# A change to a kernel

A Trainium2 kernel in raw Bass. Each change is traced through the code before it is run; then its result is given, and at the end why.

## The inputs

From the reference program:

~~~python
kernel_name = 'mk_metaformer_d1_conv_nchw256_r4_8d0fac'
~~~

The reference program's inputs, by name, type and shape:

~~~text
x: float32 [4, 64, 16, 16]
L0_conv_w_off: float32 [27, 64, 3, 3]
L0_conv_b_off: float32 [27]
L0_conv_w_dcn: float32 [64, 64, 3, 3]
L0_ffn_Wg: float32 [64, 8]
L0_ffn_bg: float32 [8]
L0_ffn_W1: float32 [8, 64, 256]
L0_ffn_b1: float32 [8, 256]
L0_ffn_W2: float32 [8, 256, 64]
L0_ffn_b2: float32 [8, 64]
~~~

## The kernel

This version passes the check below.

~~~python
from contextlib import ExitStack
import concourse.bass as bass
from concourse import mybir
F32 = mybir.dt.float32
F32R = mybir.dt.float32r
I32 = mybir.dt.int32
U32 = mybir.dt.uint32
ACT = mybir.ActivationFunctionType
ALU = mybir.AluOpType
P = 128
NB, C, H, W = 4, 64, 16, 16
HW = H * W
NT = HW // P
KS = 3
TAPS = KS * KS
OM = 3 * TAPS
OMG = 32
O = 64
E, HID = 8, 256
HC = HID // P
PAIRS = E // 2
ST = HW // P
RPT = P // W
HP, WP = H + 2, W + 2
GROUP = 3
UNITS = TAPS // GROUP
SLOTS = NB * TAPS
HALVES = NB // 2
HT = 2 * HW
V_PIECES = [(0, 5), (5, 4)]
LN_C_EPS, LN_T_EPS = 1e-6, 1e-5
DIRECT, HAT_RING = 2, 3
AT_RING, A_RING, H_RING = 3, 9, 3
WARM = 9
SECOND = 32
GATE_ROWS = SECOND + 2 * E
PE_ORDER = (
    "xnT0 early4 conv0 xnT1 omT0 V0.0 conv1 V1.1 xnT2 omT1 V0.1 conv2 T0 xnT3 T1 omT2 T2 V2.0 conv3 M0 T3 hT2.0 T4 hT2.1 T5 omT3 T6 T7 "
    "V1.0 T8 M1 T9 M2 T10 hT3.0 T11 T12 oT0 T13 hT3.1 T14 M3 T15 M4 T16 xT0 T17 V2.1 M5 V3.0 oT1 M6 M7 xT1 V3.1 H0.0.0 gate0 M8 "
    "H0.0.1 H0.1.0 M9 H0.1.1 oT2 wdT0 H0.2.0 M10 sp0.1 sp0.0 O0.0 M11 H0.2.1 oT3 H0.3.0 O0.1 xT2 xT3 H0.3.1 gate1 O0.2 H1.0.0 "
    "H1.0.1 O0.3 H1.1.0 H1.1.1 wdT1 H1.2.0 H1.2.1 O1.0 H1.3.0 sp1.0 O1.1 sp1.1 H1.3.1 O1.2 O1.3.0 O1.3.1 F0 Fa1.0 Fa1.1 F1.0 F1.1 "
).split()
ACT_ORDER = (
    "xpl0 xfl0 om0 xpl1 xfl1 vs0.0 abs0 tanhm0 om1 vs1.1 xpl2 xfl2 om2 vs0.1 E0 abs1 E2 xpl3 E1 abs2 tanhm2 om3 xfl3 vs2.0 E3 "
    "hs2.0 E4 hs2.1 tanhm1 E8 abs3 tanhm3 E10 E11 hs3.0 hs3.1 E15 xs0 E16 E17 vs2.1 osv1 selr0 xs1 vs3.1 g0.0.0.0 g0.0.0.1 osv2 "
    "tanhd0 g0.0.1.0 g0.0.1.1 g0.1.0.0 g0.1.0.1 g0.1.1.0 g0.1.1.1 wts0 g0.2.0.0 g0.2.0.1 ss0.0 osv3 g0.2.1.0 g0.2.1.1 g0.3.0.0 "
    "g0.3.0.1 xs2 xs3 g0.3.1.0 g0.3.1.1 tanhd1 g1.0.0.0 g1.0.0.1 g1.0.1.0 g1.0.1.1 g1.1.0.0 g1.1.0.1 g1.1.1.0 g1.1.1.1 g1.2.0.0 "
    "wts1 g1.2.0.1 g1.2.1.0 g1.2.1.1 g1.3.0.0 g1.3.0.1 g1.3.1.0 g1.3.1.1 "
).split()
DVE_ORDER = (
    "stats0 sums0 xn0 stats1 xpu0 xn1 base0 xpu1 pos0 dist0 xn2 xn3 relu0 haty0 xpu2 pos1 first0 first1 dist1 first2 xpu3 relu1 "
    "pos2 pr1.0 dist2 pr1.1 relu2 haty2 pr2.0 pr2.1 E5 haty1 pos3 E6 dist3 pr3.0 E7 pr3.1 relu3 pr4.0 E9 haty3 pr4.1 osv0 pr5.0 "
    "E12 vs1.0 E13 pr5.1 E14 st0 lna0 pd6 pd7 st1 vs3.0 lna1 pd8 top0 pd9 idx0 wd0 pd10 st2 pd11 ss0.1 lna2 st3 tmp0.0 lna3 "
    "tmp0.1 top1 tmp0.2 idx1 wd1 tmp0.3 ss1.0 tmp1.0 ss1.1 tmp1.1 tmp1.2 tmp1.3.0 tmp1.3.1 fin0 fin1.0 fin1.1 "
).split()
POOL_ORDER = (
    "rstd0 rstd1 dw3 rstdt0 sel0 rstdt1 rstdt2 rstdt3 ya0.0 ya0.1 ya0.2 ya0.3 ya1.0 ya1.1 ya1.2 "
).split()
ORDERS = dict(PE=PE_ORDER, ACT=ACT_ORDER, DVE=DVE_ORDER, POOL=POOL_ORDER)
HOMES = {
    'p': (
        "xnT0 xnT1 xnT2 xnT3 hT2.0 omT3 oT0 oT1 xT1 oT2 xT2 Fa1.0 F1.0 "
    ),
    'c': (
        "conv0 omT0 conv1 omT1 conv2 omT2 conv3 hT2.1 hT3.0 hT3.1 xT0 wdT0 oT3 xT3 wdT1 Fa1.1 F1.1 "
    ),
    'h': (
        "V0.0 V1.1 V0.1 V2.0 V1.0 V2.1 V3.0 V3.1 gate0 H0.0.1 H0.1.1 sp0.1 H0.3.0 H0.3.1 H1.0.0 H1.1.0 H1.2.0 H1.3.0 "
        "H1.3.1 "
    ),
    1: (
        "T0 T2 T4 T7 T9 T10 T12 T14 T15 T16 O1.3.1 "
    ),
    0: (
        "T1 T3 T5 T6 T8 T11 T13 T17 "
    ),
    'o': (
        "O0.1 O0.2 O0.3 O1.0 O1.2 F0 "
    ),
    't': (
        "H0.0.0 H0.1.0 H0.2.0 sp0.0 H0.2.1 gate1 H1.0.1 H1.1.1 H1.2.1 sp1.0 sp1.1 "
    ),
    'y': (
        "O0.0 O1.1 O1.3.0 "
    ),
}
BANK = {step: home for home, steps in HOMES.items() for step in steps.split()}
def engine_of(step):
    return next(n for n, order in ORDERS.items() if step in order)
def upto(step):
    order = ORDERS[engine_of(step)]
    kind = kind_of(step)
    return sum(kind_of(s) == kind for s in order[:order.index(step) + 1])
def kind_of(step):
    return step.rstrip("0123456789.")
def numbers(step):
    return [int(n) for n in step[len(kind_of(step)):].split(".")]
def metaformer_kernel(nc, x_tok, x_ch, w_off, b_off, w_dcn, wg, bg, w1, b1, w2, b2, out):
    ctx = ExitStack()
    with ctx:
        def sb(name, shape, dt=F32):
            return ctx.enter_context(nc.sbuf_tensor(name, shape, dt))
        def ps(name, n=512):
            return ctx.enter_context(nc.psum_tensor(name, [P, n], F32))
        def sem(name):
            return ctx.enter_context(nc.semaphore(name))
        xt = sb("xt", [P, NB * NT, C])
        xc = sb("xc", [P, HALVES, HW])
        woff = sb("woff", [P, 2 * KS, OMG])
        wdcn = sb("wdcn", [P, TAPS, O])
        w1_sb = sb("w1_sb", [P, PAIRS, HID])
        w2_sb = sb("w2_sb", [P, E, HC, O])
        wg_sb = sb("wg_sb", [P, E])
        boff_bc = sb("boff_bc", [P, OM])
        bg_bc = sb("bg_bc", [P, E])
        b1_col = sb("b1_col", [P, E * HC])
        b2_col = sb("b2_col", [P, PAIRS])
        ident = sb("ident", [P, P])
        fold = sb("fold", [P, O])
        omsum = sb("omsum", [P, OMG])
        sel = sb("sel", [GATE_ROWS, PAIRS, 2 * O], F32R)
        grid = sb("grid", [P, W])
        eight = sb("eight", [P, E])
        power = sb("power", [P, NB * NT])
        pidx = sb("pidx", [P, 1], I32)
        prow_i = sb("prow_i", [P, 1], I32)
        pcol_i = sb("pcol_i", [P, 1], I32)
        prow = sb("prow", [P, 1])
        pcol = sb("pcol", [P, 1])
        tapyx = sb("tapyx", [P, 2 * TAPS])
        base = sb("base", [P, NT, OM])
        st1 = sb("st1", [P, NB * NT, 6])
        mv1 = sb("mv1", [P, NB * NT, 2])
        ve1 = sb("ve1", [P, NB * NT])
        rs1 = sb("rs1", [P, NB * NT])
        xn = sb("xn", [P, NB * NT, 2, C])
        xpad = sb("xpad", [P, NB, HP, WP])
        xflat = sb("xflat", [P, NB, HW])
        om_sb = sb("om_sb", [P, 2, HW])
        pos = sb("pos", [P, NB, NT, OM])
        tanh_m = sb("tanh_m", [P, NB, NT, TAPS])
        dist = sb("dist", [P, NT, 2 * TAPS, W])
        hats = sb("hats", [P, HAT_RING, NT, 2 * TAPS, W])
        hrow = sb("hrow", [P, 2, HW])
        hrow_last = sb("hrow_last", [W, 2, HW])
        spread_hats = sb("spread_hats", [P, 1 + ST, TAPS, HW])
        at = sb("at", [P, AT_RING, NT, GROUP, HW])
        a_sb = sb("a_sb", [P, A_RING, ST, HW])
        v_sb = sb("v_sb", [P, NB, ST, TAPS, O])
        o_sb = sb("o_sb", [P, NB, HW])
        t1 = sb("t1", [P, NB, NT, C])
        st2 = sb("st2", [P, NB, NT, 6])
        mv2 = sb("mv2", [P, NB, NT, 2])
        ve2 = sb("ve2", [P, NB, NT])
        rs2 = sb("rs2", [P, NB, NT])
        x2s = sb("x2s", [P, NB, HW])
        logit = sb("logit", [P, NB * NT, E])
        top = sb("top", [P, NB * NT, 8])
        topi = sb("topi", [P, NB * NT, 8], U32)
        topf = sb("topf", [P, NB * NT, 2])
        diff = sb("diff", [P, NB * NT])
        tanh_d = sb("tanh_d", [P, NB * NT])
        pw = sb("pw", [P, NB * NT, 2])
        onehot = sb("onehot", [P, NB * NT, 2, E])
        wd = sb("wd", [P, NB * NT, E])
        wd_hl = sb("wd_hl", [P, NB * NT, 3, 2 * E], F32R)
        wt = sb("wt", [GATE_ROWS, HALVES, HT], F32R)
        spread = sb("spread", [P, HALVES, PAIRS, HT])
        sel_f = spread[0:GATE_ROWS, 0, 0, :].rearrange("r (j e o) -> r j e o", j=PAIRS, e=2)
        hid = sb("hid", [P, H_RING, 2, HC, HT])
        tmp = sb("tmp", [P, HALVES, PAIRS, HT])
        ya = sb("ya", [P, HALVES, HT])
        taps_ps = ps("taps_ps", 1024)
        hid_ps = ps("hid_ps", 1024)
        bank_o, bank_y, bank_p, bank_c = ps("bank_o"), ps("bank_y"), ps("bank_p"), ps("bank_c")
        MISC = dict(p=bank_p, c=bank_c, o=bank_o)
        def misc(step):
            return MISC[BANK[step]]
        def t_bank(step):
            return taps_ps[:, BANK[step] * 512:BANK[step] * 512 + 512]
        def y_bank(step):
            return {"y": bank_y, "o": bank_o}[BANK[step]] if BANK[step] in ("y", "o") else t_bank(step)
        def tokens(z):
            return lambda flat: flat.rearrange("p (i t) -> p i t", i=2)[:, :, z * P:(z + 1) * P]
        def two_banks(step):
            return taps_ps if BANK[step] == "t" else hid_ps
        ld_xt0, ld_xt1, ld_xc, ld_woff, ld_wdcn = (sem(n) for n in ("ld_xt0", "ld_xt1", "ld_xc", "ld_woff", "ld_wdcn"))
        ld_w1, ld_w2, ld_wg, ld_boff, ld_bias = (sem(n) for n in ("ld_w1", "ld_w2", "ld_wg", "ld_boff", "ld_bias"))
        pool_const, pool_chain, dve_chain, act_chain = (sem(n) for n in ("pool_const", "pool_chain", "dve_chain", "act_chain"))
        base_ready, fold_ready, omsum_ready, sel_ready, eight_ready, xpad_zeroed = (
            sem(n) for n in ("base_ready", "fold_ready", "omsum_ready", "sel_ready", "eight_ready", "xpad_zeroed"))
        var1, rstd1, xn1_ready, xn1T, xpad_low, xpad_high, xflat_ready = (
            sem(n) for n in ("var1", "rstd1", "xn1_ready", "xn1T", "xpad_low", "xpad_high", "xflat_ready"))
        om_done, om_saved, omT, pos_ready, tanh_done, dist_ready, abs_done, relu_done = (
            sem(n) for n in ("om_done", "om_saved", "omT", "pos_ready", "tanh_done", "dist_ready", "abs_done", "relu_done"))
        v_done = sem("v_done")
        v_saved = dict(ACT=sem("v_saved_act"), DVE=sem("v_saved_dve"))
        xflat_saved = dict(ACT=sem("xflat_act"), DVE=sem("xflat_dve"))
        haty_ready, at_first, at_ready = sem("haty_ready"), sem("at_first"), sem("at_ready")
        hatT, tap_made = sem("hatT"), sem("tap_made")
        hrow_saved = dict(ACT=sem("hrow_act"), DVE=sem("hrow_dve"))
        rows_written = [sem(f"rows_written{b}") for b in range(DIRECT, NB)]
        hats_spread = [sem(f"hats_spread{u}") for u in range(UNITS * DIRECT, UNITS * NB)]
        tap_T, unit_mm = sem("tap_T"), sem("unit_mm")
        tap_saved = dict(ACT=sem("tap_saved_act"), DVE=sem("tap_saved_dve"))
        o_saved = dict(ACT=sem("o_saved_act"), DVE=sem("o_saved_dve"))
        t1T, var2, rstd2, xn2_ready, xn2T, x2s_ready = (sem(n) for n in ("t1T", "var2", "rstd2", "xn2_ready", "xn2T", "x2s_ready"))
        lg_done, diff_ready, logit_ready, index_ready, tanh_d_done, wd_ready, wdT, wt_ready, spread_done = (
            sem(n) for n in ("lg_done", "diff_ready", "logit_ready", "index_ready", "tanh_d_done", "wd_ready", "wdT", "wt_ready", "spread_done"))
        spread_saved = dict(ACT=sem("spread_act"), DVE=sem("spread_dve"))
        h_done, h_ready, y_done, tmp_ready, ya_ready, fold_done, fin_ready, stored = (
            sem(n) for n in ("h_done", "h_ready", "y_done", "tmp_ready", "ya_ready", "fold_done", "fin_ready", "stored"))
        def saved(sems, step):
            return sems[engine_of(step)], upto(step)
        rows = nc.dram_tensor("hat_rows", (NB - DIRECT, 2, W, TAPS, HW), F32).ap()
        def sources(b):
            return xflat[:, b, :] if b < DIRECT else xflat[:, b, :].rearrange("p (s x y) -> p s x y", s=ST, x=W)
        def pixels(b):
            flat = misc(f"xnT{b}")[:, 0:HW]
            return flat if b < DIRECT else flat.rearrange("p (s y x) -> p s x y", s=ST, x=W)
        def write_rows(engine, b):
            i = b - DIRECT
            engine.wait_ge(*saved(hrow_saved, f"hs{b}.0"))
            for c in range(2):
                engine.dma_start(rows[i, c, :, 0:TAPS - 1, :].rearrange("x k t -> k x t"), hrow[:, c, :]).then_inc(rows_written[i], 16)
            engine.wait_ge(*saved(hrow_saved, f"hs{b}.1"))
            engine.dma_start(rows[i, :, :, TAPS - 1, :].rearrange("c x t -> x c t"), hrow_last[:, :, :]).then_inc(rows_written[i], 16)
        block = ctx.enter_context(nc.Block())
        @block.sync
        def _(sp):
            sp.dma_start(xt[:, 0:NT, :], x_tok[:, 0:NT, :]).then_inc(ld_xt0, 16)
            sp.dma_start(xt[:, NT:, :], x_tok[:, NT:, :]).then_inc(ld_xt1, 16)
            sp.dma_start(boff_bc[:, :], b_off.partition_broadcast(P)).then_inc(ld_boff, 16)
            for half in range(2):
                sp.dma_start(wdcn[half * C:(half + 1) * C, :, :], w_dcn).then_inc(ld_wdcn, 16)
            for half in range(2):
                sp.dma_start(wg_sb[half * C:(half + 1) * C, :], wg).then_inc(ld_wg, 16)
            sp.dma_start(bg_bc[:, :], bg.partition_broadcast(P)).then_inc(ld_bias, 16)
            sp.dma_start(b1_col[:, :], b1).then_inc(ld_bias, 16)
            sp.dma_start(b2_col[:, :], b2).then_inc(ld_bias, 16)
            sp.dma_start(w1_sb[:, :, :], w1).then_inc(ld_w1, 16)
            sp.dma_start(w2_sb[:, :, :, :], w2).then_inc(ld_w2, 16)
            sp.dma_start(xc[:, :, :], x_ch).then_inc(ld_xc, 16)
            for b in range(DIRECT, NB):
                i = b - DIRECT
                if b == DIRECT:
                    write_rows(sp, b)
                sp.wait_ge(rows_written[i], 48)
                for g in range(UNITS):
                    u = UNITS * b + g
                    if i > 0:
                        sp.wait_ge(tap_made, upto(f"pd{u - UNITS}"))
                    taps = slice(GROUP * g, GROUP * g + GROUP)
                    flat = rows[i, :, :, taps, :].rearrange("c x k t -> c x (k t)")
                    shape = [W, RPT, GROUP * HW]
                    there = hats_spread[u - UNITS * DIRECT]
                    sp.dma_start(spread_hats[:, 0, taps, :], flat[1].unsqueeze(1).broadcast_to(shape)).then_inc(there, 16)
                    for s in range(ST):
                        down = flat[0, s * RPT:(s + 1) * RPT].unsqueeze(0).broadcast_to(shape)
                        sp.dma_start(spread_hats[:, 1 + s, taps, :], down).then_inc(there, 16)
            sp.wait_ge(fin_ready, upto("fin0"))
            sp.dma_start(out[0:2].rearrange("b c t -> (b c) t"), xc[:, 0, :]).then_inc(stored, 16)
            for z in range(NT):
                part = slice(z * P, (z + 1) * P)
                sp.wait_ge(fin_ready, upto(f"fin1.{z}"))
                sp.dma_start(out[2:4].rearrange("b c t -> (b c) t")[:, part], xc[:, 1, part]).then_inc(stored, 16)
            sp.wait_ge(stored, 16 * (1 + NT))
        @block.gpsimd
        def _(pool):
            def rstd(var, n, src, dst, ready):
                pool.wait_ge(var, n)
                pool.tensor_tensor(dst, src, power[:, 0:src.shape[1]], ALU.pow).then_inc(ready, 1)
            pool.memset(ident[:, :], 0.0).then_inc(pool_const, 1)
            pool.wait_ge(pool_const, 1)
            pool.affine_select(out=ident[:, :], in_=ident[:, :], compare_op=ALU.not_equal, fill=1.0, base=0,
                               pattern=[[-1, P]], channel_multiplier=1).then_inc(pool_const, 1)
            pool.memset(power[:, :], -0.5).then_inc(pool_const, 1)
            pool.iota(pidx[:, :], pattern=[[0, 1]], base=0, channel_multiplier=1).then_inc(pool_const, 1)
            pool.iota(grid[:, :], pattern=[[1, W]], base=0, channel_multiplier=0,
                      allow_small_or_imprecise_dtypes=True).then_inc(pool_const, 1)
            pool.iota(tapyx[:, 0:TAPS], pattern=[[1, KS], [0, KS]], base=-1, channel_multiplier=0,
                      allow_small_or_imprecise_dtypes=True).then_inc(pool_const, 1)
            pool.iota(tapyx[:, TAPS:], pattern=[[0, KS], [1, KS]], base=-1, channel_multiplier=0,
                      allow_small_or_imprecise_dtypes=True).then_inc(pool_const, 1)
            pool.iota(eight[:, :], pattern=[[1, E]], base=0, channel_multiplier=0,
                      allow_small_or_imprecise_dtypes=True).then_inc(eight_ready, 1)
            def make_sel():
                pool.memset(sel_f[:, :, :, :], 0.0).then_inc(pool_chain, 1)
                for i, row in enumerate((0, -E, -SECOND, -SECOND - E)):
                    pool.wait_ge(pool_chain, i + 1)
                    pool.affine_select(out=sel_f[:, :, :, :], in_=sel_f[:, :, :, :], compare_op=ALU.not_equal, fill=1.0,
                                       base=row, pattern=[[-1, PAIRS], [-PAIRS, 2], [0, O]], channel_multiplier=1).then_inc(pool_chain, 1)
            for step in POOL_ORDER:
                kind, n = kind_of(step), numbers(step)
                if kind == "sel":
                    make_sel()
                elif kind == "rstd":
                    first, last = (0, NT) if n[0] == 0 else (NT, NB * NT)
                    pool.wait_ge(pool_const, 3)
                    rstd(var1, n[0] + 1, ve1[:, first:last], rs1[:, first:last], rstd1)
                elif kind == "rstdt":
                    rstd(var2, upto(f"st{n[0]}"), ve2[:, n[0], :], rs2[:, n[0], :], rstd2)
                elif kind == "ya":
                    h, j = n
                    pool.wait_ge(tmp_ready, upto(f"tmp{h}.{j}"))
                    if j == 0:
                        for i in range(2):
                            pool.wait_ge(*saved(o_saved, f"osv{2 * h + i}"))
                        so_far = o_sb[:, 2 * h:2 * h + 2, :].rearrange("p i t -> p (i t)")
                    else:
                        pool.wait_ge(ya_ready, upto(f"ya{h}.{j - 1}"))
                        so_far = ya[:, h, :]
                    pool.tensor_tensor(ya[:, h, :], so_far, tmp[:, h, j, :], ALU.add).then_inc(ya_ready, 1)
                elif kind == "dw":
                    write_rows(pool, b=n[0])
        @block.scalar
        def _(act):
            act.dma_start(woff[:, :, :], w_off).then_inc(ld_woff, 16)
            act.wait_ge(pool_const, 3)
            act.activation(tanh_d[:, 0:1], power[:, 0:1], ACT.Gelu).then_inc(act_chain, 1)
            for step in ACT_ORDER:
                kind, n = kind_of(step), numbers(step)
                b = n[0]
                if kind == "xpl":
                    act.wait_ge(xn1T, upto(f"xnT{b}"))
                    act.wait_ge(xpad_zeroed, 1)
                    act.activation(xpad[0:C, b, 1:1 + H, 1:1 + W],
                                   misc(f"xnT{b}")[0:C, 0:HW].rearrange("p (y x) -> p y x", x=W), ACT.Copy).then_inc(xpad_low, 1)
                elif kind == "xfl":
                    act.wait_ge(xpad_high, upto(f"xpu{b}"))
                    act.activation(sources(b), pixels(b), ACT.Copy).then_inc(xflat_saved["ACT"], 1)
                elif kind == "om":
                    act.wait_ge(om_done, upto(f"conv{b}"))
                    if b >= 2:
                        act.wait_ge(omT, upto(f"omT{b - 2}"))
                    act.activation(om_sb[:, b % 2, :], misc(f"conv{b}")[:, 0:HW], ACT.Copy).then_inc(om_saved, 1)
                elif kind == "tanhm":
                    act.wait_ge(pos_ready, upto(f"pos{b}"))
                    act.activation(tanh_m[:, b, :, :], pos[:, b, :, 2 * TAPS:], ACT.Tanh, scale=0.5).then_inc(tanh_done, 1)
                elif kind == "abs":
                    act.wait_ge(dist_ready, upto(f"dist{b}"))
                    act.activation(dist[:, :, :, :], dist[:, :, :, :], ACT.Abs).then_inc(abs_done, 1)
                elif kind == "vs":
                    k0, m = V_PIECES[n[1]]
                    act.wait_ge(v_done, upto(f"V{b}.{n[1]}"))
                    act.activation(v_sb[:, b, :, k0:k0 + m, :].rearrange("p s k o -> p s (k o)"),
                                   two_banks(f"V{b}.{n[1]}")[:, :].rearrange("p (s f) -> p s f", s=ST)[:, :, 0:m * O],
                                   ACT.Copy, scale=0.5).then_inc(v_saved["ACT"], 1)
                elif kind == "E":
                    act.wait_ge(tap_T, b + 1)
                    if b >= A_RING:
                        act.wait_ge(unit_mm, (b - A_RING) // GROUP + 1)
                    act.activation(a_sb[:, b % A_RING, :, :].rearrange("p s t -> p (s t)"), t_bank(f"T{b}"),
                                   ACT.Copy).then_inc(tap_saved["ACT"], 1)
                elif kind == "osv":
                    act.wait_ge(unit_mm, UNITS * (b + 1))
                    act.activation(o_sb[:, b, :], bank_o[:, 0:HW], ACT.Copy).then_inc(o_saved["ACT"], 1)
                elif kind == "hs":
                    act.wait_ge(hatT, upto(f"hT{b}.{n[1]}"))
                    if b > DIRECT:
                        act.wait_ge(rows_written[b - DIRECT - 1], 48)
                    if n[1] == 0:
                        act.activation(hrow[:, 0:2, :].rearrange("p c t -> p (c t)"), misc(f"hT{b}.0")[:, :],
                                       ACT.Copy).then_inc(hrow_saved["ACT"], 1)
                    else:
                        act.activation(hrow_last[:, :, :].rearrange("x c t -> x (c t)"), misc(f"hT{b}.1")[0:W, :], ACT.Copy).then_inc(hrow_saved["ACT"], 1)
                elif kind == "xs":
                    act.wait_ge(xn2T, upto(f"xT{b}"))
                    act.activation(x2s[:, b, :], misc(f"xT{b}")[:, 0:HW], ACT.Copy).then_inc(x2s_ready, 1)
                elif kind == "tanhd":
                    act.wait_ge(diff_ready, upto(f"top{b}"))
                    half = slice(2 * NT * b, 2 * NT * (b + 1))
                    act.activation(tanh_d[:, half], diff[:, half], ACT.Tanh, scale=0.5).then_inc(tanh_d_done, 1)
                elif kind == "wts":
                    act.wait_ge(wdT, upto(f"wdT{b}"))
                    act.activation(wt[:, b, :], misc(f"wdT{b}")[0:GATE_ROWS, :], ACT.Copy).then_inc(wt_ready, 1)
                elif kind == "selr":
                    act.wait_ge(pool_chain, 5)
                    act.activation(sel[:, :, :], sel_f[:, :, :, :].rearrange("r j e o -> r j (e o)"), ACT.Copy).then_inc(sel_ready, 1)
                elif kind == "ss":
                    h, i = n
                    act.wait_ge(spread_done, upto(f"sp{h}.{i}"))
                    act.activation(spread[:, h, 2 * i:2 * i + 2, :].rearrange("p j t -> p (j t)"), two_banks(f"sp{h}.{i}")[:, :],
                                   ACT.Copy).then_inc(spread_saved["ACT"], 1)
                elif kind == "g":
                    h, j, c, half = n
                    m = PAIRS * h + j
                    if half == 0:
                        act.wait_ge(h_done, upto(f"H{h}.{j}.{c}"))
                    if h + j + c + half == 0:
                        act.wait_ge(ld_bias, 48)
                    if m >= H_RING and c == 0 and half == 0:
                        act.wait_ge(y_done, m - H_RING + 1)
                    col = (j + PAIRS * half) * HC + c
                    act.activation(hid[:, m % H_RING, half, c, :], two_banks(f"H{h}.{j}.{c}")[:, half * 512:(half + 1) * 512], ACT.Gelu,
                                   bias=b1_col[:, col:col + 1]).then_inc(h_ready, 1)
        @block.vector
        def _(dve):
            chain = [0]
            def chained(ins):
                chain[0] += 1
                ins.then_inc(dve_chain, 1)
                dve.wait_ge(dve_chain, chain[0])
            def norm_stats(tiles):
                for t in tiles:
                    last = dve.bn_stats(st1[:, t, :], xt[:, t, :])
                chained(last)
                for t in tiles:
                    last = dve.bn_aggr(mv1[:, t, :], st1[:, t, :])
                chained(last)
                a, z = tiles[0], tiles[-1] + 1
                dve.tensor_scalar(ve1[:, a:z], mv1[:, a:z, 1], LN_C_EPS, None, ALU.add).then_inc(var1, 1)
            def make_base():
                dve.wait_ge(pool_const, 7)
                dve.tensor_scalar(prow_i[:, :], pidx[:, :], W.bit_length() - 1, None, ALU.arith_shift_right)
                chained(dve.tensor_scalar(pcol_i[:, :], pidx[:, :], W - 1, None, ALU.bitwise_and))
                dve.tensor_copy(prow[:, :], prow_i[:, :])
                chained(dve.tensor_copy(pcol[:, :], pcol_i[:, :]))
                dve.tensor_scalar(tapyx[:, 0:TAPS], tapyx[:, 0:TAPS], prow[:, 0:1], None, ALU.add)
                chained(dve.tensor_scalar(tapyx[:, TAPS:], tapyx[:, TAPS:], pcol[:, 0:1], None, ALU.add))
                dve.wait_ge(ld_boff, 16)
                for j in range(NT):
                    dve.scalar_tensor_tensor(base[:, j, 0:TAPS], tapyx[:, 0:TAPS], float(j * RPT), boff_bc[:, 0:TAPS], ALU.add, ALU.add)
                    dve.tensor_tensor(base[:, j, TAPS:2 * TAPS], tapyx[:, TAPS:], boff_bc[:, TAPS:2 * TAPS], ALU.add)
                    last = dve.tensor_copy(base[:, j, 2 * TAPS:], boff_bc[:, 2 * TAPS:])
                last.then_inc(base_ready, 1)
            def make_fold():
                dve.wait_ge(pool_const, 2)
                for half in range(2):
                    last = dve.tensor_copy(fold[half * O:(half + 1) * O, :], ident[half * O:(half + 1) * O, half * O:(half + 1) * O])
                last.then_inc(fold_ready, 1)
            def make_sums():
                dve.wait_ge(pool_const, 2)
                for q in range(P // OMG):
                    last = dve.tensor_copy(omsum[q * OMG:(q + 1) * OMG, :], ident[q * OMG:(q + 1) * OMG, q * OMG:(q + 1) * OMG])
                last.then_inc(omsum_ready, 1)
            def distances(b):
                if b >= 1:
                    dve.wait_ge(relu_done, upto(f"relu{b - 1}"))
                dve.wait_ge(pos_ready, upto(f"pos{b}"))
                dve.tensor_tensor(dist[:, :, :, :],
                                  pos[:, b, :, 0:2 * TAPS].unsqueeze(3).broadcast_to([P, NT, 2 * TAPS, W]),
                                  grid[:, :].unsqueeze(1).unsqueeze(1).broadcast_to([P, NT, 2 * TAPS, W]),
                                  ALU.subtract).then_inc(dist_ready, 1)
            def masked(b):
                dve.wait_ge(relu_done, upto(f"relu{b}"))
                dve.wait_ge(tanh_done, upto(f"tanhm{b}"))
                dve.scalar_tensor_tensor(hats[:, b % HAT_RING, :, 0:TAPS, :], tanh_m[:, b, :, :].unsqueeze(3).broadcast_to([P, NT, TAPS, H]), 1.0,
                                         hats[:, b % HAT_RING, :, 0:TAPS, :], ALU.add, ALU.mult).then_inc(haty_ready, 1)
            def first_product(k):
                shape = [P, NT, H, W]
                dve.wait_ge(haty_ready, 1)
                dve.tensor_tensor(at[:, 0, :, k, :].rearrange("p j (y x) -> p j y x", x=W),
                                  hats[:, 0, :, k, :].unsqueeze(3).broadcast_to(shape),
                                  hats[:, 0, :, TAPS + k, :].unsqueeze(2).broadcast_to(shape), ALU.mult).then_inc(at_first, 1)
            def product(u, j):
                b, g = divmod(u, UNITS)
                k0 = GROUP * g
                dve.wait_ge(haty_ready, upto(f"haty{b}"))
                if u >= AT_RING:
                    dve.wait_ge(tap_T, GROUP * (u - AT_RING + 1))
                shape = [P, GROUP, H, W]
                dve.tensor_tensor(
                    at[:, u % AT_RING, j, :, :].rearrange("p k (y x) -> p k y x", x=W),
                    hats[:, b % HAT_RING, j, k0:k0 + GROUP, :].unsqueeze(3).broadcast_to(shape),
                    hats[:, b % HAT_RING, j, TAPS + k0:TAPS + k0 + GROUP, :].unsqueeze(2).broadcast_to(shape), ALU.mult).then_inc(at_ready, 1)
            def spread_product(u):
                k0 = GROUP * (u % UNITS)
                slot = GROUP * u
                dve.wait_ge(hats_spread[u - UNITS * DIRECT], 16 * (1 + ST))
                dve.wait_ge(unit_mm, (slot + GROUP - 1 - A_RING) // GROUP + 1)
                dve.tensor_tensor(
                    a_sb[:, slot % A_RING:slot % A_RING + GROUP, :, :],
                    spread_hats[:, 1:, k0:k0 + GROUP, :].rearrange("p s k t -> p k s t"),
                    spread_hats[:, 0, k0:k0 + GROUP, :].unsqueeze(2).broadcast_to([P, GROUP, ST, HW]), ALU.mult).then_inc(tap_made, 1)
            def token_stats(b):
                dve.wait_ge(t1T, upto(f"oT{b}"))
                chained(dve.tensor_tensor(t1[:, b, :, :], misc(f"oT{b}")[:, 0:NT * O].rearrange("p (j o) -> p j o", j=NT),
                                          xt[:, NT * b:NT * b + NT, :], ALU.add))
                for j in range(NT):
                    last = dve.bn_stats(st2[:, b, j, :], t1[:, b, j, :])
                chained(last)
                for j in range(NT):
                    last = dve.bn_aggr(mv2[:, b, j, :], st2[:, b, j, :])
                chained(last)
                dve.tensor_scalar(ve2[:, b, :], mv2[:, b, :, 1], LN_T_EPS, None, ALU.add).then_inc(var2, 1)
            def top_two(h):
                dve.wait_ge(lg_done, upto(f"gate{h}"))
                dve.wait_ge(ld_bias, 48)
                tiles = range(2 * NT * h, 2 * NT * (h + 1))
                half = slice(tiles[0], tiles[-1] + 1)
                gates = two_banks(f"gate{h}")[:, :].rearrange("p (j f) -> p j f", j=NT)[:, :, 0:2 * E]
                chained(dve.tensor_tensor(logit[:, half, :].rearrange("p (i j) m -> p i j m", j=NT), gates.rearrange("p j (i m) -> p i j m", i=2),
                                          bg_bc[:, :].unsqueeze(1).unsqueeze(1).broadcast_to([P, 2, NT, E]), ALU.add))
                for t in tiles:
                    last = dve.max(top[:, t, :], logit[:, t, :])
                chained(last)
                dve.tensor_tensor(diff[:, half], top[:, half, 0], top[:, half, 1], ALU.subtract).then_inc(diff_ready, 1)
            def indices(h):
                tiles = range(2 * NT * h, 2 * NT * (h + 1))
                half = slice(tiles[0], tiles[-1] + 1)
                for t in tiles:
                    last = dve.max_index(topi[:, t, :], top[:, t, :], logit[:, t, :])
                chained(last)
                chained(dve.tensor_copy(topf[:, half, :], topi[:, half, 0:2]))
                dve.wait_ge(eight_ready, 1)
                chained(dve.tensor_tensor(onehot[:, half, :, :], eight[:, :].unsqueeze(1).unsqueeze(1).broadcast_to([P, 2 * NT, 2, E]),
                                          topf[:, half, :].unsqueeze(3).broadcast_to([P, 2 * NT, 2, E]), ALU.is_equal))
            def weights(h):
                half = slice(2 * NT * h, 2 * NT * (h + 1))
                dve.wait_ge(tanh_d_done, upto(f"tanhd{h}"))
                dve.tensor_scalar(pw[:, half, 0], tanh_d[:, half], 0.5, 0.5, ALU.mult, ALU.add)
                chained(dve.tensor_scalar(pw[:, half, 1], tanh_d[:, half], -0.5, 0.5, ALU.mult, ALU.add))
                chained(dve.tensor_tensor(onehot[:, half, :, :], onehot[:, half, :, :],
                                          pw[:, half, :].unsqueeze(3).broadcast_to([P, 2 * NT, 2, E]), ALU.mult))
                chained(dve.tensor_tensor(wd[:, half, :], onehot[:, half, 0, :], onehot[:, half, 1, :], ALU.add))
                thrice = wd[:, half, :].unsqueeze(2).broadcast_to([P, 2 * NT, 3, E])
                chained(dve.tensor_copy(wd_hl[:, half, :, 0:E], thrice))
                dve.tensor_tensor(wd_hl[:, half, :, E:], thrice, wd_hl[:, half, :, 0:E].bitcast(F32), ALU.subtract).then_inc(wd_ready, 1)
            dve.memset(xpad[:, :, :, :], 0.0).then_inc(xpad_zeroed, 1)
            make_fold()
            for step in DVE_ORDER:
                kind, n = kind_of(step), numbers(step)
                b = n[0]
                if kind == "stats":
                    if b == 0:
                        dve.wait_ge(ld_xt0, 16)
                        norm_stats(range(NT))
                    else:
                        dve.wait_ge(ld_xt1, 16)
                        norm_stats(range(NT, NB * NT))
                elif kind == "base":
                    make_base()
                elif kind == "sums":
                    make_sums()
                elif kind == "xn":
                    dve.wait_ge(rstd1, 1 if b == 0 else 2)
                    for t in range(NT * b, NT * b + NT):
                        last = dve.tensor_scalar(xn[:, t, :, :], xt[:, t, :].unsqueeze(1).broadcast_to([P, 2, C]), mv1[:, t, 0:1],
                                                 rs1[:, t:t + 1], ALU.subtract, ALU.mult)
                    last.then_inc(xn1_ready, 1)
                elif kind == "xpu":
                    dve.wait_ge(xn1T, upto(f"xnT{b}"))
                    dve.wait_ge(xpad_zeroed, 1)
                    dve.tensor_copy(xpad[C:P, b, 1:1 + H, 0:W],
                                    misc(f"xnT{b}")[C:P, 0:HW].rearrange("p (y x) -> p y x", x=W)).then_inc(xpad_high, 1)
                elif kind == "xfl":
                    dve.wait_ge(xpad_low, upto(f"xpl{b}"))
                    dve.tensor_copy(sources(b), pixels(b)).then_inc(xflat_saved["DVE"], 1)
                elif kind == "pos":
                    dve.wait_ge(omT, upto(f"omT{b}"))
                    dve.wait_ge(base_ready, 1)
                    dve.tensor_tensor(pos[:, b, :, :], misc(f"omT{b}")[:, 0:NT * OMG].rearrange("p (j m) -> p j m", j=NT)[:, :, 0:OM],
                                      base[:, :, :], ALU.add).then_inc(pos_ready, 1)
                elif kind == "dist":
                    distances(b)
                elif kind == "relu":
                    dve.wait_ge(abs_done, upto(f"abs{b}"))
                    if b >= HAT_RING:
                        dve.wait_ge(at_ready, upto(f"pr{UNITS * (b - HAT_RING + 1) - 1}.1"))
                    dve.tensor_scalar(hats[:, b % HAT_RING, :, :, :], dist[:, :, :, :], 1.0, 0.0, ALU.subtract, ALU.min).then_inc(relu_done, 1)
                elif kind == "first":
                    first_product(b)
                elif kind == "pr":
                    product(*n)
                elif kind == "pd":
                    spread_product(b)
                elif kind == "hs":
                    dve.wait_ge(hatT, upto(f"hT{b}.{n[1]}"))
                    if b > DIRECT:
                        dve.wait_ge(rows_written[b - DIRECT - 1], 48)
                    if n[1] == 0:
                        dve.tensor_copy(hrow[:, 0:2, :].rearrange("p c t -> p (c t)"),
                                        misc(f"hT{b}.0")[:, :]).then_inc(hrow_saved["DVE"], 1)
                    else:
                        dve.tensor_copy(hrow_last[:, :, :].rearrange("x c t -> x (c t)"), misc(f"hT{b}.1")[0:W, :]).then_inc(hrow_saved["DVE"], 1)
                elif kind == "haty":
                    masked(b)
                elif kind == "vs":
                    k0, m = V_PIECES[n[1]]
                    dve.wait_ge(v_done, upto(f"V{b}.{n[1]}"))
                    dve.tensor_scalar(v_sb[:, b, :, k0:k0 + m, :].rearrange("p s k o -> p s (k o)"),
                                      two_banks(f"V{b}.{n[1]}")[:, :].rearrange("p (s f) -> p s f", s=ST)[:, :, 0:m * O],
                                      0.5, None, ALU.mult).then_inc(v_saved["DVE"], 1)
                elif kind == "E":
                    dve.wait_ge(tap_T, b + 1)
                    if b >= A_RING:
                        dve.wait_ge(unit_mm, (b - A_RING) // GROUP + 1)
                    dve.tensor_copy(a_sb[:, b % A_RING, :, :].rearrange("p s t -> p (s t)"), t_bank(f"T{b}")).then_inc(tap_saved["DVE"], 1)
                elif kind == "osv":
                    dve.wait_ge(unit_mm, UNITS * (b + 1))
                    dve.tensor_copy(o_sb[:, b, :], bank_o[:, 0:HW]).then_inc(o_saved["DVE"], 1)
                elif kind == "st":
                    token_stats(b)
                elif kind == "lna":
                    dve.wait_ge(rstd2, upto(f"rstdt{b}"))
                    dve.wait_ge(xn1T, upto(f"xnT{b}"))
                    for j in range(NT):
                        last = dve.tensor_scalar(xn[:, NT * b + j, :, :], t1[:, b, j, :].unsqueeze(1).broadcast_to([P, 2, C]),
                                                 mv2[:, b, j, 0:1], rs2[:, b, j:j + 1], ALU.subtract, ALU.mult)
                    last.then_inc(xn2_ready, 1)
                elif kind == "top":
                    top_two(b)
                elif kind == "idx":
                    indices(b)
                elif kind == "wd":
                    weights(b)
                elif kind == "ss":
                    h, i = n
                    dve.wait_ge(spread_done, upto(f"sp{h}.{i}"))
                    dve.tensor_copy(spread[:, h, 2 * i:2 * i + 2, :].rearrange("p j t -> p (j t)"),
                                    two_banks(f"sp{h}.{i}")[:, :]).then_inc(spread_saved["DVE"], 1)
                elif kind == "tmp":
                    h, j = n[0:2]
                    dve.wait_ge(y_done, upto("O" + step[3:]))
                    dve.wait_ge(*saved(spread_saved, f"ss{h}.{j // 2}"))
                    if len(n) == 2:
                        dve.scalar_tensor_tensor(tmp[:, h, j, :], y_bank("O" + step[3:])[:, :], b2_col[:, j:j + 1], spread[:, h, j, :],
                                                 ALU.add, ALU.mult).then_inc(tmp_ready, 1)
                    else:
                        part = tokens(n[2])
                        dve.scalar_tensor_tensor(part(tmp[:, h, j, :]), part(y_bank("O" + step[3:])[:, :]), b2_col[:, j:j + 1],
                                                 part(spread[:, h, j, :]), ALU.add, ALU.mult).then_inc(tmp_ready, 1)
                elif kind == "fin":
                    dve.wait_ge(fold_done, upto("F" + step[3:]))
                    dve.wait_ge(ld_xc, 16)
                    part = slice(0, HW) if len(n) == 1 else slice(n[1] * P, (n[1] + 1) * P)
                    dve.tensor_tensor(xc[:, b, part], misc("F" + step[3:])[:, part], xc[:, b, part], ALU.add).then_inc(fin_ready, 1)
        @block.tensor
        def _(pe):
            released = {}
            def take(name, *waits):
                for sem_, value in released.get(name, ()):
                    pe.wait_ge(sem_, value)
                released[name] = waits
            def keep_warm(n, bank):
                for _ in range(n):
                    pe.matmul(bank[:, 0:P], ident[:, :], ident[:, :], start=True, stop=True)
            def take_two(step, *waits):
                if BANK[step] == "t":
                    take(0, *waits)
                    take(1, *waits)
                else:
                    take("h", *waits)
            pe.wait_ge(pool_const, 2)
            keep_warm(WARM, bank_y)
            for step in PE_ORDER:
                kind, n = kind_of(step), numbers(step)
                b = n[0]
                if kind == "early":
                    keep_warm(b, bank_y)
                elif kind == "late":
                    pe.wait_ge(*saved(o_saved, f"osv{NB - 1}"))
                    keep_warm(b, bank_o)
                elif kind == "xnT":
                    take(BANK[step], (xpad_low, upto(f"xpl{b}")), (xpad_high, upto(f"xpu{b}")), saved(xflat_saved, f"xfl{b}"))
                    pe.wait_ge(xn1_ready, upto(f"xn{b}"))
                    for j in range(NT):
                        last = pe.transpose(misc(step)[:, j * P:(j + 1) * P], xn[:, NT * b + j, :, :].rearrange("p h c -> p (h c)"), ident[:, :])
                    last.then_inc(xn1T, 1)
                elif kind == "conv":
                    take(BANK[step], (om_saved, upto(f"om{b}")))
                    if b == 0:
                        pe.wait_ge(ld_woff, 16)
                    pe.wait_ge(xpad_low, upto(f"xpl{b}"))
                    pe.wait_ge(xpad_high, upto(f"xpu{b}"))
                    for i in range(2 * KS):
                        kx, ky = divmod(i, KS)
                        q = i % 4
                        last = pe.matmul(misc(step)[q * OMG:(q + 1) * OMG, 0:HW], woff[:, i, :], xpad[:, b, ky:ky + H, 2 * kx:2 * kx + W],
                                         start=(i < 4), stop=(i >= 2))
                    last.then_inc(om_done, 1)
                elif kind == "omT":
                    take(BANK[step], (pos_ready, upto(f"pos{b}")))
                    pe.wait_ge(omsum_ready, 1)
                    pe.wait_ge(om_saved, upto(f"om{b}"))
                    for j in range(NT):
                        last = pe.matmul(misc(step)[:, j * OMG:(j + 1) * OMG], om_sb[:, b % 2, j * P:(j + 1) * P], omsum[:, :],
                                         start=True, stop=True)
                    last.then_inc(omT, 1)
                elif kind == "V":
                    k0, m = V_PIECES[n[1]]
                    take_two(step, saved(v_saved, f"vs{b}.{n[1]}"))
                    pe.wait_ge(ld_wdcn, 32)
                    pe.wait_ge(*saved(xflat_saved, f"xfl{b}"))
                    for s in range(ST):
                        rows = slice(s * C, (s + 1) * C)
                        last = pe.matmul(two_banks(step)[:, s * 512:s * 512 + m * O], xflat[rows, b, s * P:(s + 1) * P],
                                         wdcn[rows, k0:k0 + m, :], start=True, stop=True)
                    last.then_inc(v_done, 1)
                elif kind == "T":
                    u, k = divmod(b, GROUP)
                    take(BANK[step], saved(tap_saved, f"E{b}"))
                    if u == 0:
                        pe.wait_ge(at_first, k + 1)
                    else:
                        for j in range(NT):
                            pe.wait_ge(at_ready, upto(f"pr{u}.{j}"))
                    for st in range(ST):
                        for j in range(NT):
                            last = pe.transpose(t_bank(step)[:, st * HW + j * P:st * HW + (j + 1) * P],
                                                at[:, u % AT_RING, j, k, st * P:(st + 1) * P], ident[:, :])
                    last.then_inc(tap_T, 1)
                elif kind == "hT":
                    take(BANK[step], saved(hrow_saved, f"hs{b}.{n[1]}"))
                    pe.wait_ge(haty_ready, upto(f"haty{b}"))
                    first, m = (0, P) if n[1] == 0 else (TAPS - 1, W)
                    for c in range(2):
                        for j in range(NT):
                            flat = hats[:, b % HAT_RING, j, c * TAPS:(c + 1) * TAPS, :].rearrange("p k x -> p (k x)")
                            last = pe.transpose(misc(step)[0:m, c * HW + j * P:c * HW + (j + 1) * P], flat[:, first * W:first * W + m], ident[:, :])
                    last.then_inc(hatT, 1)
                elif kind == "M":
                    img, g = divmod(b, UNITS)
                    if g == 0:
                        take("o", saved(o_saved, f"osv{img}"))
                        for piece in range(len(V_PIECES)):
                            pe.wait_ge(*saved(v_saved, f"vs{img}.{piece}"))
                    if img < DIRECT:
                        for slot in range(GROUP * b, GROUP * b + GROUP):
                            pe.wait_ge(*saved(tap_saved, f"E{slot}"))
                    else:
                        pe.wait_ge(tap_made, upto(f"pd{b}"))
                    for slot in range(GROUP * b, GROUP * b + GROUP):
                        k = slot % TAPS
                        for st in range(ST):
                            last = pe.matmul(bank_o[st * O:(st + 1) * O, 0:HW], v_sb[:, img, st, k, :], a_sb[:, slot % A_RING, st, :],
                                             start=(k == 0), stop=(k == TAPS - 1))
                    last.then_inc(unit_mm, 1)
                elif kind == "oT":
                    take(BANK[step], (var2, upto(f"st{b}")))
                    pe.wait_ge(fold_ready, 1)
                    pe.wait_ge(*saved(o_saved, f"osv{b}"))
                    for j in range(NT):
                        last = pe.matmul(misc(step)[:, j * O:(j + 1) * O], o_sb[:, b, j * P:(j + 1) * P], fold[:, :], start=True, stop=True)
                    last.then_inc(t1T, 1)
                elif kind == "xT":
                    take(BANK[step], (x2s_ready, upto(f"xs{b}")))
                    pe.wait_ge(xn2_ready, upto(f"lna{b}"))
                    for j in range(NT):
                        last = pe.transpose(misc(step)[:, j * P:(j + 1) * P], xn[:, NT * b + j, :, :].rearrange("p h c -> p (h c)"), ident[:, :])
                    last.then_inc(xn2T, 1)
                elif kind == "gate":
                    take_two(step, (diff_ready, upto(f"top{b}")))
                    pe.wait_ge(ld_wg, 32)
                    for i in (2 * b, 2 * b + 1):
                        pe.wait_ge(x2s_ready, upto(f"xs{i}"))
                        for j in range(NT):
                            rows = slice(j * C, (j + 1) * C)
                            first = j * 512 + (i - 2 * b) * E
                            last = pe.matmul(two_banks(step)[:, first:first + E], x2s[rows, i, j * P:(j + 1) * P], wg_sb[rows, :],
                                             start=True, stop=True)
                    last.then_inc(lg_done, 1)
                elif kind == "wdT":
                    take(BANK[step], (wt_ready, upto(f"wts{b}")))
                    pe.wait_ge(wd_ready, upto(f"wd{b}"))
                    for t in range(2 * NT):
                        rows = wd_hl[:, 2 * NT * b + t, :, :].rearrange("p n e -> p (n e)").bitcast(F32)
                        last = pe.transpose(misc(step)[0:GATE_ROWS, t * P:(t + 1) * P], rows, ident[:, :])
                    last.then_inc(wdT, 1)
                elif kind == "sp":
                    h, i = n
                    take_two(step, saved(spread_saved, f"ss{h}.{i}"))
                    pe.wait_ge(sel_ready, 1)
                    pe.wait_ge(wt_ready, upto(f"wts{h}"))
                    for q in range(2):
                        rows = slice(q * SECOND, q * SECOND + 2 * E)
                        last = pe.matmul(two_banks(step)[:, q * 512:(q + 1) * 512], sel[rows, 2 * i + q, :], wt[rows, h, :], start=True, stop=True)
                    last.then_inc(spread_done, 1)
                elif kind == "H":
                    h, j, c = n
                    take_two(step, (h_ready, upto(f"g{h}.{j}.{c}.1")))
                    if h + j + c == 0:
                        pe.wait_ge(ld_w1, 16)
                    for i in (2 * h, 2 * h + 1):
                        pe.wait_ge(x2s_ready, upto(f"xs{i}"))
                    for half in range(2):
                        rows = slice(half * C, (half + 1) * C)
                        last = pe.matmul(two_banks(step)[:, half * 512:(half + 1) * 512], w1_sb[rows, j, c * P:(c + 1) * P],
                                         x2s[rows, 2 * h:2 * h + 2, :], start=True, stop=True)
                    last.then_inc(h_done, 1)
                elif kind == "O":
                    h, j = n[0:2]
                    take(BANK[step], (tmp_ready, upto("tmp" + step[1:])))
                    if h + j == 0:
                        pe.wait_ge(ld_w2, 16)
                    for c in range(HC):
                        pe.wait_ge(h_ready, upto(f"g{h}.{j}.{c}.1"))
                    part = tokens(n[2]) if len(n) == 3 else lambda flat: flat
                    for c in range(HC):
                        for half in range(2):
                            last = pe.matmul(part(y_bank(step)[O * half:O * half + O, :]), w2_sb[:, j + PAIRS * half, c, :],
                                             part(hid[:, (PAIRS * h + j) % H_RING, half, c, :]), start=(c == 0), stop=(c == HC - 1))
                    last.then_inc(y_done, 1)
                elif kind == "F" and len(n) == 1:
                    take(BANK[step], (fin_ready, upto(f"fin{b}")))
                    pe.wait_ge(ya_ready, upto(f"ya{b}.{PAIRS - 1}"))
                    for i in range(2):
                        last = pe.matmul(misc(step)[i * O:(i + 1) * O, 0:HW], fold[:, :], ya[:, b, i * HW:(i + 1) * HW], start=True, stop=True)
                    last.then_inc(fold_done, 1)
                elif kind == "Fa":
                    take(BANK[step], (fin_ready, upto("fin" + step[2:])))
                    part = slice(n[1] * P, (n[1] + 1) * P)
                    pe.wait_ge(ya_ready, upto(f"ya{b}.{PAIRS - 2}"))
                    for i in range(2):
                        pe.matmul(misc(step)[i * O:(i + 1) * O, part], fold[:, :], ya[:, b, i * HW:(i + 1) * HW][:, part],
                                  start=True, stop=False)
                elif kind == "F":
                    part = slice(n[1] * P, (n[1] + 1) * P)
                    pe.wait_ge(tmp_ready, upto(f"tmp{b}.{PAIRS - 1}.{n[1]}"))
                    for i in range(2):
                        last = pe.matmul(misc(step)[i * O:(i + 1) * O, part], fold[:, :],
                                         tmp[:, b, PAIRS - 1, i * HW:(i + 1) * HW][:, part], start=False, stop=True)
                    last.then_inc(fold_done, 1)
def kernel(**inputs):
    import numpy as np
    import concourse.bacc as bacc
    from concourse.bass_utils import run_bass_kernel_spmd
    x = np.asarray(inputs["x"])
    w_off = np.asarray(inputs["L0_conv_w_off"])
    b_off = np.asarray(inputs["L0_conv_b_off"])
    order = np.concatenate([np.arange(TAPS) * 2, np.arange(TAPS) * 2 + 1, np.arange(2 * TAPS, 3 * TAPS)])
    off = w_off[order].transpose(3, 1, 2, 0)
    pairs = np.zeros((2, C, 2, KS, OMG), w_off.dtype)
    pairs[0, :, 0, :, :OM], pairs[1, :, 0, :, :OM], pairs[0, :, 1, :, :OM] = off[0], off[1], off[2]
    arrays = {
        "x_tok": x.reshape(NB, C, NT, P).transpose(3, 0, 2, 1).reshape(P, NB * NT, C),
        "x_ch": x.reshape(HALVES, 2 * C, HW).transpose(1, 0, 2),
        "w_off": pairs.reshape(P, 2 * KS, OMG),
        "b_off": b_off[order],
        "w_dcn": np.asarray(inputs["L0_conv_w_dcn"]).reshape(O, C, TAPS).transpose(1, 2, 0),
        "wg": np.asarray(inputs["L0_ffn_Wg"]),
        "bg": np.asarray(inputs["L0_ffn_bg"]),
        "w1": np.asarray(inputs["L0_ffn_W1"]).reshape(2, PAIRS, C, HID).transpose(0, 2, 1, 3).reshape(P, PAIRS, HID),
        "b1": np.asarray(inputs["L0_ffn_b1"]).reshape(E * HC, P).T,
        "w2": np.asarray(inputs["L0_ffn_W2"]).reshape(E, HC, P, O).transpose(2, 0, 1, 3),
        "b2": np.asarray(inputs["L0_ffn_b2"]).reshape(2, PAIRS, O).transpose(0, 2, 1).reshape(2 * O, PAIRS),
    }
    arrays = {f"in_{n}": np.ascontiguousarray(a) for n, a in arrays.items()}
    nc = bacc.Bacc("TRN2", target_bir_lowering=False, num_devices=1)
    args = [nc.dram_tensor(n, a.shape, mybir.dt.from_np(a.dtype), kind="ExternalInput").ap() for n, a in arrays.items()]
    out = nc.dram_tensor("out_0", (NB, C, HW), F32, kind="ExternalOutput").ap()
    metaformer_kernel(nc, *args, out)
    r = run_bass_kernel_spmd(nc, [arrays], core_ids=[0])
    return r.results[0]["out_0"].reshape(NB, C, H, W)
~~~

## The check

Each version is built for the chip and then run in the instruction-level simulator with its race detector on. The run must end, and the outputs must be finite and agree with the reference within bounds. A version can fail by a data race, a semaphore race, a deadlock, NaN or inf, wrong values, a read of memory that it has not written, or a refusal by the build. The simulator fills memory that was never written with NaN and refuses most reads of bytes that still belong to an earlier tile. The race detector takes semaphore waits and drains, with what follows from them, as order. Queue order serves between TensorE's matmuls and transposes, except in the row-tile case below; on another engine it does not order a compute instruction's write after an earlier compute instruction's read, whatever the distance. It also counts as data races, when nothing orders them, two engines on one PSUM bank and 32-partition quadrant, reads included; two matmuls from different row tiles of one tiling mode into one bank and quadrant; and two Pool instructions in which different Q7 cores both read or both write the same 16 partitions, the cores being counted from each operand's start partition. A wait on an engine's compute instruction covers its earlier compute instructions. Most reads of SBUF or PSUM bytes last written under another tensor's name are refused, padding included.

## Change 1, to the kernel above

~~~diff
--- before.py
+++ after.py
@@ -32,6 +32,7 @@
 DIRECT, HAT_RING = 2, 3
 AT_RING, A_RING, H_RING = 3, 9, 3
 WARM = 9
+SKEW, SKEW_RUN = (12, 4), 2048
 SECOND = 32
 GATE_ROWS = SECOND + 2 * E
 PE_ORDER = (
@@ -200,6 +201,7 @@
         hatT, tap_made = sem("hatT"), sem("tap_made")
         hrow_saved = dict(ACT=sem("hrow_act"), DVE=sem("hrow_dve"))
         rows_written = [sem(f"rows_written{b}") for b in range(DIRECT, NB)]
+        skewed = sem("skewed")
         hats_spread = [sem(f"hats_spread{u}") for u in range(UNITS * DIRECT, UNITS * NB)]
         tap_T, unit_mm = sem("tap_T"), sem("unit_mm")
         tap_saved = dict(ACT=sem("tap_saved_act"), DVE=sem("tap_saved_dve"))
@@ -258,6 +260,10 @@
                     for s in range(ST):
                         down = flat[0, s * RPT:(s + 1) * RPT].unsqueeze(0).broadcast_to(shape)
                         sp.dma_start(spread_hats[:, 1 + s, taps, :], down).then_inc(there, 16)
+                    if g == 0:
+                        for engines in SKEW:
+                            sp.dma_start(tmp[0:engines, i, :, :].rearrange("p j t -> p (j t)")[:, 0:SKEW_RUN],
+                                         w2.rearrange("(a b) e c o -> a (b e c o)", b=2)[0:engines, 0:SKEW_RUN]).then_inc(skewed, 16)
             sp.wait_ge(fin_ready, upto("fin0"))
             sp.dma_start(out[0:2].rearrange("b c t -> (b c) t"), xc[:, 0, :]).then_inc(stored, 16)
             for z in range(NT):
@@ -614,6 +620,7 @@
                     h, j = n[0:2]
                     dve.wait_ge(y_done, upto("O" + step[3:]))
                     dve.wait_ge(*saved(spread_saved, f"ss{h}.{j // 2}"))
+                    dve.wait_ge(skewed, 16 * len(SKEW) * HALVES)
                     if len(n) == 2:
                         dve.scalar_tensor_tensor(tmp[:, h, j, :], y_bank("O" + step[3:])[:, :], b2_col[:, j:j + 1], spread[:, h, j, :],
                                                  ALU.add, ALU.mult).then_inc(tmp_ready, 1)
~~~

### Trace

1. Hunks in order.
   - Constants `SKEW, SKEW_RUN = (12, 4), 2048`.
   - A new semaphore `skewed`.
   - In the SP loop, at `g == 0` of each image b = 2, 3 (i = 0, 1), two DMAs from the `w2` DRAM input into `tmp[0:engines, i, :, :]`, each adding 16 to `skewed`.
   - In the DVE `tmp` step, one more wait, `dve.wait_ge(skewed, 16 * len(SKEW) * HALVES)`.
   - No PSUM bank is touched and no tensor is added.

2. Shapes. `tmp` is `[P, HALVES, PAIRS, HT]` with HT = 2·256 = 512, so one `i` slice holds 4·512 = 2048 floats per partition. `"p j t -> p (j t)"` merges contiguous dims, and `0:SKEW_RUN` is the whole run, 8192 bytes. The source `w2` is (128, 8, 2, 64), contiguous with 1024 floats per row. `"(a b) e c o -> a (b e c o)"` with b = 2 gives 64 rows of 2048. Rows 0:12 and 0:4 exist, and both sides are `[12, 2048]` or `[4, 2048]` in F32. There is no cast, which matters since a DMA from SP may not cast. The destination's dim 0 steps one partition, and the last dim is contiguous. Access is in bounds and legal.

3. Does the count match the wait? The loop `for b in range(DIRECT, NB)` runs twice, `g == 0` holds once in each, and SKEW has two entries: 4 DMAs, 64 in total. The wait is 16·2·2 = 64. Several DMAs share one semaphore, a pattern that is dangerous for an intermediate count, but 64 is the full sum and can be met only once all four have finished. Nothing clears it and no smaller value is waited on. No semaphore race.

4. Can the wait hang DVE? For i = 0, g = 0, SP waits on `rows_written[0]` for 48, then issues. For i = 1, g = 0 it waits on `rows_written[1]` and on `tap_made` up to pd6 (u = 9, u − UNITS = 6). pd6 stands in DVE_ORDER far ahead of `tmp0.0`, and `pd9`, also ahead of `tmp0.0`, already needs the `hats_spread` DMAs issued just before the skew pair of i = 1. The new DMAs wait on nothing themselves. No cycle closes.

5. DVE and Pool against the new writes. The first use of `tmp` is the DVE write in `tmp0.0`, which comes after the wait for 64, so it follows every skew DMA. Pool's `ya` reads follow through `tmp_ready`, and PE's `F1.z` reads follow through `tmp_ready` as well. DVE rewrites all 128 partitions of a slice before a consumer reads it, so the w2 numbers never reach the output. `w2` is only read, also by the `ld_w2` load, and two reads do not conflict.

6. The pair inside one trip. At i = 0, the first DMA writes `tmp[0:12, 0, ...]`, columns 0:2048. The second, issued next by `for engines in SKEW:` with engines = 4, writes `tmp[0:4, 0, ...]`, the same columns. Partitions 0–3, all 8192 bytes of each, are written twice. Question: does anything order these two writes? Between the two `sp.dma_start` calls no `sp.wait_ge(skewed, ...)` appears; the loop body is just the DMA and its `then_inc`.

7. Does the queue order them? Both are HWDGE DMAs from SP. With slowest dims 12 and 4, k is 12 and 4, on overlapping low-numbered engines. The Trainium skill's DMA page says that descriptors on one engine and queue start in order but that an earlier write is not guaranteed finished when a later one completes, and that the completion semaphore is the ordering to rely on. Shared engines therefore do not order the writes. The values agree, both taking w2 rows 0–3, but unordered accesses are judged by bytes and not by values. The pair at i = 1 repeats the overlap in slice 1.

8. Across trips, i = 0 writes `tmp[:, 0]` and i = 1 writes `tmp[:, 1]`, which are disjoint. The `spread_hats` DMAs around them go to another tensor. Only the pairs inside a trip collide.

9. Weighing. Shapes, wait total, liveness and later readers all close. The remaining fault is the overlap on partitions 0–3 between the 12-row and 4-row DMAs, with no wait between them, and it is present on every schedule. The values stay correct, so wrong output is not expected. The doubt is whether the detector credits the SP queue with order for write after write; the stated rules grant order to waits and drains. The forecast is a data race between the first two skew DMAs.

Verdict before the run: it fails with a data race (chance of passing: 24 in 100).

### Result

The version failed with a data race.

~~~text
RaceCondition: Single-core race (core 0)
WRITE(tmp) without proper synchronization with prior op WRITE(tmp) that updates skewed to 16, but this WRITE only waited on skewed >= 0. Both are SDMA packets (numbered per (queue, engine) ring, over the whole run, in the order their producers registered them): prior is packets on HWDGE queue of SP (qSPDynamicHW) engines 0,1,2,3,4,5,6,7,8,9,10,11 (#19 on engine 0); current is packets on HWDGE queue of SP (qSPDynamicHW) engines 0,1,2,3 (#20 on engine 0): same ring (engine 0), but no packet from #19 up to (not including) #20 carries DMB or WB, and a bit on the later packet itself orders nothing  [cut]
Prior Instruction I-74 :  SP DMACopy out=[dt.float32@tmp_set:[[4096, 12], [1, 2048]]] in=[dt.float32@in_w2_set:[[2048, 12], [1, 2048]]] queue=qSPDynamicHW mode=Copy oob_is_err=True cce_op=AluOpType.bypass single_packet=False ant_dge_precooked=True  update:S[skewed]+=16
Current Instruction I-75 :  SP DMACopy out=[dt.float32@tmp_set:[[4096, 4], [1, 2048]]] in=[dt.float32@in_w2_set:[[2048, 4], [1, 2048]]] queue=qSPDynamicHW mode=Copy oob_is_err=True cce_op=AluOpType.bypass single_packet=False ant_dge_precooked=True  update:S[skewed]+=16
~~~

## Trying a fix

Step 6 found this fault: the message's I-74 and I-75 are the 12-row and 4-row DMAs on `tmp` at i = 0, #19 and #20 on engine 0, both writing partitions 0 to 3, with `skewed >= 0`. The i = 1 pair repeats it, so both need disjoint destinations.

~~~diff
--- before.py
+++ after.py
@@ -263,5 +263,5 @@
                     if g == 0:
                         for engines in SKEW:
-                            sp.dma_start(tmp[0:engines, i, :, :].rearrange("p j t -> p (j t)")[:, 0:SKEW_RUN],
+                            sp.dma_start(tmp[engines:2 * engines, i, :, :].rearrange("p j t -> p (j t)")[:, 0:SKEW_RUN],
                                          w2.rearrange("(a b) e c o -> a (b e c o)", b=2)[0:engines, 0:SKEW_RUN]).then_inc(skewed, 16)
             sp.wait_ge(fin_ready, upto("fin0"))
~~~

The destinations become partitions 12 to 23 and 4 to 7, which share no byte, and `i` separates the two pairs. Row counts 12 and 4, sources and run length stay, so the engine split stays too. The total of 64 on `skewed` still precedes every DVE write of `tmp`, and Pool and PE read only after `tmp_ready`. No wait is added, so no new deadlock. The remaining risk is a second fault that the first hid. Chance of passing: 93 in 100.

The patched version passed the check.

The run confirms that disjoint destinations cure the fault with no added order; the patched version was not run on a chip. The patch keeps the number and size of the DMAs but moves their destinations: in each slice they no longer write partitions 0 to 3 and 8 to 11, and now write 12 to 23 as well as 4 to 7. "so both need disjoint destinations" is too strong: an SP wait on `skewed` after each 12-row DMA would also order the writes. Both pairs moved together, so neither move is tested alone.

## Why change 1 failed

The rule that decides the case is in the Trainium skill's DMA page: sharing an engine and queue does not order two DMAs' writes; the completion semaphore does. Before the change no DMA wrote `tmp`; DVE was its only writer.

On a chip the write order is equally unguaranteed. The result would not suffer here: both DMAs carry the same w2 rows, and DVE overwrites each `tmp` slice before it is read.

The trace in hindsight. The forecast was right. Steps 6 and 7 decided it and hold. Recounted: 4 · 512 = 2048 floats, 8192 bytes per partition; 64 source rows; 4 DMAs · 16 = 64; u = 9 waits on pd6. The result settles the doubt in step 9 whether the detector credits the SP queue with order for write after write: it does not. The pair at i = 1 was not run to a report; the patched version separates it too. That DVE's wait for 64 can be met, as steps 3 and 4 held, is borne out by the patched version, which keeps the same total.

To carry over. When a change issues several DMAs into one buffer, from one queue or several, intersect their destination partitions and columns pairwise. Either remove an overlap, as the patch does, or order it by a wait for the earlier DMA's full completion count before the later one is issued, even when the data are equal and the ring is shared.
